# A change to a kernel

A Trainium2 kernel in raw Bass. Each change is traced through the code before it is run; then its result is given, and at the end why.

## The inputs

The reference program's inputs, by name, type and shape:

~~~text
x: float32 [3125, 256]
src: int32 [100000]
dst: int32 [100000]
edge_weight: float32 [100000]
L0_gnn_W: float32 [2, 256, 256]
L0_gnn_attn_l: float32 [2, 256]
L0_gnn_attn_r: float32 [2, 256]
L0_gnn_bias: float32 [2, 256]
L0_ffn_Wg: float32 [256, 8]
L0_ffn_bg: float32 [8]
L0_ffn_W1: float32 [8, 256, 512]
L0_ffn_b1: float32 [8, 512]
L0_ffn_W2: float32 [8, 512, 256]
L0_ffn_b2: float32 [8, 256]
L1_ffn_W_gat: float32 [256, 16]
L1_ffn_att_src: float32 [4, 4]
L1_ffn_att_dst: float32 [4, 4]
L1_ffn_b_gat: float32 [16]
L1_ffn_ln_gamma: float32 [16]
L1_ffn_ln_beta: float32 [16]
L1_ffn_W1: float32 [4, 256, 512]
L1_ffn_b1: float32 [4, 512]
L1_ffn_W2: float32 [4, 512, 256]
L1_ffn_b2: float32 [4, 256]
L1_ffn_edge_index: int32 [2, 65536]
L2_gnn_W_nb: float32 [256, 256]
L2_gnn_b_nb: float32 [256]
L2_gnn_W_self: float32 [256, 256]
L2_gnn_b_self: float32 [256]
L2_ffn_router_w1: float32 [256, 128]
L2_ffn_router_b1: float32 [128]
L2_ffn_router_w2: float32 [128, 6]
L2_ffn_router_b2: float32 [6]
L2_ffn_expert_w1: float32 [6, 256, 256]
L2_ffn_expert_b1: float32 [6, 256]
L2_ffn_expert_w2: float32 [6, 256, 256]
L2_ffn_expert_b2: float32 [6, 256]
L2_ffn_expert_w3: float32 [6, 256, 256]
L2_ffn_expert_b3: float32 [6, 256]
L3_gnn_W: float32 [256, 8, 32]
L3_gnn_att_src: float32 [8, 32]
L3_gnn_att_dst: float32 [8, 32]
L3_gnn_bias: float32 [256]
L3_ffn_router_w: float32 [8, 256]
L3_ffn_w1: float32 [8, 256, 256]
L3_ffn_b1: float32 [8, 256]
L3_ffn_w2: float32 [8, 256, 256]
L3_ffn_b2: float32 [8, 256]
~~~

## The kernel

This version passes the check below. Parts that the changes do not touch are left out, as marked.

~~~python
from contextlib import ExitStack, contextmanager
import concourse.bass as bass
from concourse import mybir
ALU = mybir.AluOpType
ACT = mybir.ActivationFunctionType
F32 = mybir.dt.float32
I32 = mybir.dt.int32
BF16 = mybir.dt.bfloat16
U32 = mybir.dt.uint32
AX = mybir.AxisListType.X
P = 128
D = 256
# ... lines 13 to 16 left out
SLOTS = 8
# ... lines 18 to 36 left out
    def sb(self, name, shape, dt=F32):
        return self.stack.enter_context(self.nc.sbuf_tensor(f"{self.name}_{name}", shape, dt))
    def sem(self, name):
        s = self.nc.alloc_semaphore(f"{self.name}_{name}")
        self.sems.append(s)
        return s
# ... lines 43 to 49 left out
class Ahead:
    def __init__(self, nc, stack, name, w_in, b_in, w_out, b_out):
        self.E, self.HT = w_in.shape[0], w_in.shape[2] // P
        E, HT = self.E, self.HT
        sb = lambda n, shape: stack.enter_context(nc.sbuf_tensor(f"{name}_{n}", shape, F32))
        self.w1, self.w2 = sb("w1", [P, E, KT, HT * P]), sb("w2", [P, E, HT, D])
        self.b1, self.b2 = sb("b1", [P, E, HT]), sb("b2", [P, E, D])
        self.landed, self.count = nc.alloc_semaphore(f"{name}_landed"), 3 + E
# ... lines 58 to 65 left out
class Chain:
    def __init__(self, eng, sem):
        self.eng, self.sem, self.n = eng, sem, 0
# ... lines 69 to 72 left out
    def add(self, ins):
        self.n += 1
        ins.then_inc(self.sem, 1)
    def join(self):
        self.eng.wait_ge(self.sem, self.n)
    def restart(self):
        self.eng.sem_clear(self.sem)
# ... lines 80 to 104 left out
        sb = lambda n, shape, dt=F32: st.sb(f"{self.tag}_{n}", shape, dt)
        sem = lambda n: st.sem(f"{self.tag}_{n}")
# ... lines 107 to 135 left out
def build_graphs(nc, c, m, g, weight, weights_main, wide_row, setting, x):
# ... lines 137 to 143 left out
    first, second = (nc.dram_tensor(f"main_{n}", (P * F + HALO, 2), I32, kind="Internal").ap() for n in ("first", "second"))
    ranks = nc.dram_tensor("gate_ranks", (P * NT, 1), I32, kind="Internal").ap()
    with stage(nc, "graphs") as st:
        sb, sem = st.sb, st.sem
# ... lines 148 to 191 left out
        ps = c.psum
# ... lines 193 to 217 left out
        with nc.Block() as block:
# ... lines 219 to 241 left out
            def _(sp):
# ... lines 243 to 257 left out
                rows_of(m, m.tmp_i, weight)
# ... lines 259 to 758 left out
def prepare(nc, c, name, src, weights, width, norm=True, bias=None, attend=None, transposed=False,
            hidden=None, rows=None, own=None, xn_rows=False, scores=None, neighbours=None, keep_xt=False, add=False, ready=None, lead=False, place=None, kept_rows=None, keep_xn=False, row_bias=None, rectify=False, plus=None, xn_to=None, ahead=None, extremes=None):
    NB = c.NT // U
    H = attend[0] if attend else 0
# ... lines 763 to 769 left out
    with stage(nc, name) as st:
        sb, sem = st.sb, st.sem
# ... lines 772 to 790 left out
        stored, spread, hidden_in, hidden_out = (sem(n) for n in ("stored", "spread", "hidden_in", "hidden_out"))
        warmed, warm = sb("warmed", [P, 1]), sem("warm")
        ps = c.psum
# ... lines 794 to 808 left out
        if ready is None and not transposed:
            if hidden:
                loads.append((w[:, 0, 0:width], weights))
            else:
                loads += [(w[:, k, V:V + width], weights[:, k, :]) for k in range(KT)]
        if transposed:
            for a in range(2):
                loads.append((raw[:, a, :, :], weights[a].rearrange("(k p) n -> p k n", p=P)))
# ... lines 817 to 827 left out
        with nc.Block() as block:
            @block.sync
            def _(sp):
                with nc.allow_non_contiguous_dma(reason="small weights, loaded once"):
# ... lines 832 to 1019 left out
            def _(pool):
# ... lines 1021 to 1024 left out
                for t in range(c.NT):
# ... lines 1026 to 1029 left out
                    pool.indirect_dma_start(
                        out=rows[:, :], out_offset=bass.IndirectOffsetOnAxis(ap=c.node[:, t:t + 1].bitcast(U32), axis=0),
                        in_=row, in_offset=None, bounds_check=last_node, oob_is_err=False).then_inc(spread, 16)
                    if place is not None:
                        pool.indirect_dma_start(
                            out=own[:, :], out_offset=bass.IndirectOffsetOnAxis(ap=place[:, t:t + 1].bitcast(U32), axis=0),
                            in_=row, in_offset=None, bounds_check=last_place, oob_is_err=False).then_inc(spread, 16)
                pool.wait_ge(spread, (16 if place is None else 32) * c.NT)
def count_neighbours(nc, c, name, table, base_row, counts):
# ... lines 1039 to 1045 left out
    with stage(nc, name) as st:
        sb, sem = st.sb, st.sem
# ... lines 1048 to 1059 left out
        chain_sem, sized, spread, known = (sem(n) for n in ("chain", "sized", "spread", "known"))
# ... lines 1061 to 1065 left out
        ps = c.psum
# ... lines 1067 to 1086 left out
        with nc.Block() as block:
# ... lines 1088 to 1153 left out
            def _(pe):
# ... lines 1155 to 1157 left out
                pe.matmul(ps[:, 6, 0:(PAIRS + 1) * 3], c.ones[0:1, :], wide[:, :, :].rearrange("o i k -> o (i k)"), start=True, stop=True).then_inc(spread, 1)
# ... lines 1159 to 1194 left out
            def _(dve):
# ... lines 1196 to 1210 left out
                dve.wait_ge(spread, 1)
# ... lines 1212 to 1293 left out
def attend_dense(nc, c, name, counts, rows, own_rows, out, clear, per_tile):
# ... lines 1295 to 1303 left out
    with stage(nc, name) as st:
        sb, sem = st.sb, st.sem
# ... lines 1306 to 1326 left out
        diagonal, spread, lifted, joined = (sem(n) for n in ("diagonal", "spread", "lifted", "joined"))
        weighed, multiplied = (sem(n) for n in ("weighed", "multiplied"))
        lowered, scaled, factored, faded, finished = (sem(n) for n in ("lowered", "scaled", "factored", "faded", "finished"))
        ps = c.psum
# ... lines 1331 to 1346 left out
        with nc.Block() as block:
# ... lines 1348 to 1379 left out
            def _(act):
                act.wait_ge(warm, 1)
                act.activation(warmed[:, :], warmed[:, :], ACT.Exp)
# ... lines 1383 to 1395 left out
                def lift(b, g, q, first):
                    n = b * NG + g
                    if q == 0 and first:
                        when(act, c, spread, b + 1)
# ... lines 1400 to 1411 left out
                def fades(b, g):
                    when(act, c, lowered, b * NG + g + 1)
                    act.activation(fade[:, :, :], fade[:, :, :], ACT.Exp).then_inc(scaled, 1)
                def older(b, g, size):
# ... lines 1416 to 1419 left out
                def group(b, g, first=False, last=False):
# ... lines 1421 to 1427 left out
                    if not first:
                        older(b, g - 1, G)
                with act.Fori(0, bands) as b:
                    for k in range(2):
                        when(act, c, apart, b * 2 + k + 1)
                        part = factors[:, 2:6, :] if k == 0 else factors[:, 0:2, :]
                        act.activation(part, part, ACT.Exp).then_inc(raised, 1)
# ... lines 1435 to 1444 left out
                    older(b, NG - 1, LAST)
            @block.tensor
            def _(pe):
# ... lines 1448 to 1453 left out
                def spreads(b):
# ... lines 1455 to 1458 left out
                    pe.matmul(spread_too, c.ones[:, :], diag[:, 0:G, :].rearrange("p k n -> p (k n)"), start=True, stop=True).then_inc(spread, 1)
# ... lines 1460 to 1637 left out
def attend_features(nc, c, name, counts, base_row, rows, own, neighbours, ends, out, state):
# ... lines 1639 to 1642 left out
    SPAN, EXACT, PARTS, OPEN = 60.0, 256, 3, 2
    assert HI == Q * QH and KT == 2
    assert tuple(state.shape) == (NG * G * P, ST)
    with stage(nc, name) as st:
        sb, sem = st.sb, st.sem
# ... lines 1648 to 1665 left out
        ended, flipped, gapped, gap_flipped, squared, spread = (sem(n) for n in ("ended", "flipped", "gapped", "gap_flipped", "squared", "spread"))
# ... lines 1667 to 1671 left out
        ps = c.psum
# ... lines 1673 to 1682 left out
        def groups(eng, b, body, first=0):
# ... lines 1684 to 1688 left out
        with nc.Block() as block:
# ... lines 1690 to 1735 left out
            def _(act):
                act.sem_inc(stored, 32)
                act.wait_ge(warm, 1)
                act.activation(warmed[:, :], warmed[:, :], ACT.Exp)
                bands = bands_of(act)
                with act.Fori(0, bands) as b:
# ... lines 1742 to 1758 left out
                    act.activation(dist[:, :, :], dist[:, :, :], ACT.Exp).then_inc(raised, 1)
                    for q in range(Q):
# ... lines 1761 to 1767 left out
                        if q + 1 < Q:
                            when(act, c, apart, b * Q + (q + 2))
                            act.activation(dist[:, :, :], dist[:, :, :], ACT.Exp).then_inc(raised, 1)
# ... lines 1771 to 1773 left out
                    def group(b, g, n):
                        opening = isinstance(g, int) and g < OPEN
                        more = not (isinstance(g, int) and g == NG - 1)
                        if more and not opening:
# ... lines 1778 to 1780 left out
                        act.activation(scale[:, 0:n, :], scale[:, 0:n, :], ACT.Exp).then_inc(scaled, 1)
                        if opening:
# ... lines 1783 to 1795 left out
            def _(pe):
# ... lines 1797 to 1807 left out
                pe.matmul(ps[:, 6, 0:D], c.ones[:, :], diag[:, :, :].rearrange("p k n -> p (k n)"), start=True, stop=True).then_inc(spread, 1)
# ... lines 1809 to 1831 left out
            def _(dve):
# ... lines 1833 to 1873 left out
                dve.wait_ge(spread, 1)
# ... lines 1875 to 1933 left out
                        ch.join()
                        ch.add(dve.tensor_tensor(den, den, new_den, ALU.add))
                        ch.add(dve.tensor_tensor(new_num, new_num, agg, ALU.add))
                        ch.join()
                        ch.add(dve.tensor_scalar(h, den, 0.0, None, ALU.is_gt))
                        ch(dve.tensor_scalar(new_den, den, 1e-37, None, ALU.max))
                        ch(dve.reciprocal(new_den, new_den))
                        ch.add(dve.tensor_tensor(agg, new_num, new_den, ALU.mult))
                        ch(dve.tensor_scalar(s, h, -1.0, 1.0, ALU.mult, ALU.add))
                        ch(dve.tensor_tensor(new_num, s, own_x, ALU.mult))
                        ch(dve.tensor_tensor(agg, agg, new_num, ALU.add))
                        ch.add(dve.tensor_tensor(x, x, agg, ALU.add))
                        ch(dve.tensor_scalar(h, h, -0.5, -2.0 * FLOOR, ALU.add, ALU.mult))
                        ch(dve.tensor_tensor(peak, t, h, ALU.min))
                        dve.sem_inc(finished, 1)
                    groups(dve, b, finish)
                    ch.restart()
                    ch(dve.tensor_scalar(level[:, :], level[:, :], 1.0, None, ALU.add))
                    ch(dve.tensor_tensor(turnover[:, :], level[:, :], levels[:, :], ALU.is_ge))
                    ch.add(dve.scalar_tensor_tensor(upper[:, :], turnover[:, :], -SPAN, upper[:, :], ALU.mult, ALU.add))
                    ch.add(dve.scalar_tensor_tensor(lower[:, :], turnover[:, :], -SPAN, lower[:, :], ALU.mult, ALU.add))
                    ch(dve.tensor_scalar(turnover[:, :], turnover[:, :], -1.0, 1.0, ALU.mult, ALU.add))
                    ch(dve.tensor_tensor(level[:, :], level[:, :], turnover[:, :], ALU.mult))
                    ch(dve.tensor_scalar(cut[:, 0:1], level[:, :], float(EXACT), float(EXACT), ALU.mult, ALU.add))
                ch.restart()
class Stream:
    def __init__(self, c, table, base_row):
        self.base_row, self.columns = base_row, table.shape[1]
        self.table, self.NT = table, c.NT
    def total(self, eng):
        return eng.value_load(self.base_row[0:1, self.NT:self.NT + 1], min_val=1, max_val=self.columns - 4 * WIDE)
    def rounds(self, total):
        return (total + RING * SLOTS) // (RING * SLOTS)
    def octet(self, o):
        return self.table[:, bass.ds(o * SLOTS, SLOTS)]
    def bounds(self, eng, t):
        begins = eng.value_load(self.base_row[0:1, bass.ds(t, 1)], min_val=0, max_val=self.columns - 4 * WIDE)
        ends = eng.value_load(self.base_row[0:1, bass.ds(t + 1, 1)], min_val=SLOTS, max_val=self.columns - 4 * WIDE)
        return begins, ends
def fill_masks(dve, ch, c, masks):
    row = c.iota[:, 0:SLOTS].unsqueeze(2).broadcast_to([P, SLOTS, SLOTS])
    slot = c.iota[:, 0:SLOTS].unsqueeze(1).broadcast_to([P, SLOTS, SLOTS])
    ch.add(dve.tensor_tensor(masks[:, 0, :, :], slot, row, ALU.is_lt))
    ch.add(dve.tensor_tensor(masks[:, 1, :, :], slot, row, ALU.is_ge))
    ch.add(dve.memset(masks[:, 2, :, :], 0.0))
    ch.join()
    ch(dve.tensor_scalar(masks[:, 0:2, :, :], masks[:, 0:2, :, :], FLOOR, None, ALU.mult))
def mask_of(masks, row, H):
    return masks[:, :, :, :].rearrange("p k r j -> p (k r j)")[:, bass.ds(row * SLOTS, SLOTS)].unsqueeze(2).broadcast_to([P, SLOTS, H])
def closing_row(ends, o):
    return SLOTS + ends % SLOTS + (ends // SLOTS - o + 65535) // 65536 * SLOTS
def attend_heads_beside_experts(nc, c, name, table, base_row, rows, H, bias, tiny, router, w_in, b_in, w_out, b_out, out):
    DH = D // H
    VW = H * (DH + 1)
    RW = D + H
    E, HT = w_in.shape[0], w_in.shape[2] // P
    G, ADDED = 4, SLOTS
    SIZES = (1,) + (G,) * ((c.NT - 1) // G)
    FIRST = [sum(SIZES[:g]) for g in range(len(SIZES))]
    stream = Stream(c, table, base_row)
    assert HT == 2 and E == 2 * G and sum(SIZES) == c.NT
    with stage(nc, name) as st:
        sb, sem = st.sb, st.sem
        idx = sb("idx", [P, RING, SLOTS], I32)
        got = sb("got", [P, RING * SLOTS * RW])
        e, d = sb("e", [P, SLOTS + 1, H]), sb("d", [P, SLOTS + 1, H])
        rows_v = sb("v", [P, 2, SLOTS, H, DH + 1])
        masks, nobody = sb("masks", [P, 3, SLOTS, SLOTS]), sb("nobody", [1, RW])
        top, rden = sb("top", [P, H]), sb("rden", [P, H])
        acc, flat = sb("acc", [P, H, DH + 1]), sb("flat", [P, D])
        bias_all = sb("bias", [P, D])
        w1, w2, wr = sb("w1", [P, E, KT, HT * P]), sb("w2", [P, E, HT, D]), sb("wr", [P, KT, E])
        b1, b2 = sb("b1", [P, E, HT]), sb("b2", [E, D])
        g_now, g_turned = sb("g_now", [P, G, E]), sb("g_turned", [E, G, P])
        h = sb("h", [P, 2, HT, G * P])
        stats, moments, rstd, xn = sb("stats", [P, G, 6]), sb("moments", [P, G, 2]), sb("rstd", [P, G]), sb("xn", [P, G, D])
        xt = sb("xt", [P, G, KT, P])
        s, t1, oh1, oh2 = (sb(n, [P, G, E]) for n in ("s", "t1", "oh1", "oh2"))
        m1, m2, i1, u, z, g1, g2 = (sb(n, [P, G]) for n in ("m1", "m2", "i1", "u", "z", "g1", "g2"))
        warmed, warm = sb("warmed", [P, 1]), sem("warm")
# ... lines 2014 to 2027 stand in the diff
            def attend(t, *halves):
                begins, ends = stream.bounds(eng, t)
                tile(t, begins, ends, lambda half: steps(halves[half]))
            def steps(listed):
                for k, g, size in listed:
                    step(k, g, size)
            def pair(place, g, size, before):
                return ([(place + 2 * G, g - 1, before)] if before and place < 4 else []) + [(place, g, size)]
            attend(0, [], [])
            for j in range(G):
                attend(1 + j, pair(2 * j, 0, 1, 0), pair(2 * j + 1, 0, 1, 0))
            for j in range(G):
                attend(1 + G + j, pair(2 * j, 1, G, 1), pair(2 * j + 1, 1, G, 1))
            last = len(SIZES) - 1
            with eng.Fori(3, last + 1) as i:
                for j in range(G):
                    attend((i - 1) * G + (j + 1), pair(2 * j, i - 1, G, G), pair(2 * j + 1, i - 1, G, G))
            for k in range(4):
                steps([(8 + k, last - 1, G), (k, last, G)])
            steps([(k, last, G) for k in range(4, 12)])
        first_of = lambda g, size: 0 if size == 1 else (g - 1) * G + 1
        buffer = lambda o: got[:, bass.ds((o % RING) * (SLOTS * RW), SLOTS * RW)].rearrange("p (s w) -> p s w", w=RW)
        weighed_rows = lambda o: rows_v[:, bass.ds(o % 2, 1), :, :, :].rearrange("p o s h d -> p (o s) h d")
        totals = ps[:, 6, 0:VW]
        with nc.Block() as block:
            @block.sync
            def _(sp):
                rounds = stream.rounds(stream.total(sp))
                def load(o, a):
                    sp.dma_start(idx[:, a, :], stream.octet(o)).then_inc(idx_in[a], 16)
                for a in range(RING):
                    load(a, a)
                sp.wait_ge(blank, 2)
                sp.dma_start(rows[c.N:c.N + 1, :], nobody[:, :]).then_inc(blank_in, 16)
                sp.dma_start(bias_all[:, :], bias.rearrange("(o n) -> o n", o=1).broadcast_to([P, D])).then_inc(loaded, 16)
                with nc.allow_non_contiguous_dma(reason="biases, one column per block"):
                    sp.dma_start(w1[:, :, :, :], w_in.rearrange("e (k p) n -> p e k n", p=P)).then_inc(weights_in, 16)
                    sp.dma_start(w2[:, :, :, :], w_out.rearrange("e (k p) n -> p e k n", p=P)).then_inc(weights_in, 16)
                    for k in range(KT):
                        sp.dma_start(wr[:, k, :], router[:, k, :]).then_inc(weights_in, 16)
                    for x in range(E):
                        sp.dma_start(b1[:, x, :], b_in[x, :].rearrange("(k p) -> p k", p=P)).then_inc(weights_in, 16)
                    sp.dma_start(b2[:, :], b_out).then_inc(weights_in, 16)
                with sp.Fori(0, rounds) as q:
                    for a in range(RING):
                        when(sp, c, gathered[a], (q + 1) * (16 * SLOTS))
                        sp.sem_inc(arrived, 1)
                        load(q * RING + (RING + a), a)
                for a in range(RING):
                    when(sp, c, idx_in[a], rounds * 16 + 16)
            @block.gpsimd
            def _(pool):
                rounds = stream.rounds(stream.total(pool))
                last_node, last_row = pool.to_reg(c.N - 1), pool.to_reg(c.N)
                pool.wait_ge(blank_in, 16)
                with pool.Fori(0, rounds) as q:
                    for a in range(RING):
                        when(pool, c, idx_in[a], (q + 1) * 16)
                        when(pool, c, freed, q * RING + (a + 1))
                        for k in range(SLOTS):
                            at = (a * SLOTS + k) * RW
                            pool.indirect_dma_start(
                                out=got[:, at:at + RW], out_offset=None, in_=rows[:, :],
                                in_offset=bass.IndirectOffsetOnAxis(ap=idx[:, a, k:k + 1].bitcast(U32), axis=0),
                                bounds_check=last_row, oob_is_err=False).then_inc(gathered[a], 16)
                for g, size in enumerate(SIZES):
                    pool.wait_ge(added, 1 + (g + 1) * E)
                    for t in range(FIRST[g], FIRST[g] + size):
                        pool.indirect_dma_start(
                            out=out[:, :], out_offset=bass.IndirectOffsetOnAxis(ap=c.node[:, t:t + 1].bitcast(U32), axis=0),
                            in_=c.x[:, t * D:(t + 1) * D], in_offset=None, bounds_check=last_node, oob_is_err=False).then_inc(stored, 16)
                pool.wait_ge(stored, 16 * c.NT)
            @block.scalar
            def _(act):
                act.wait_ge(warm, 1)
# ... lines 2103 to 2120 stand in the diff
                    for m in range(HT):
                        when(act, c, product, turn * HT + (m + 1))
                        act.activation(h[:, x % 2, m, 0:size * P], ps[:, m, 0:size * P], ACT.Gelu,
                                       bias=b1[:, x, m:m + 1]).then_inc(hidden, 1)
                def step(k, g, size):
                    if k == 0:
                        when(act, c, varied, g + 1)
                        act.activation(rstd[:, 0:size], rstd[:, 0:size], ACT.Sqrt).then_inc(rooted, 1)
                    if k == 2:
                        when(act, c, flipped, g + 1)
                        for q in range(-(-size // 2)):
                            n = min(2, size - 2 * q)
                            ins = act.activation(xt[:, 2 * q:2 * q + n, :, :].rearrange("p u k n -> p (u k n)"), ps[:, 4 + q, 0:n * D], ACT.Copy)
                        ins.then_inc(turned, 1)
                    if k == 3:
                        when(act, c, gate_shifted, g + 1)
                        act.activation(t1[:, 0:size, :], t1[:, 0:size, :], ACT.Exp).then_inc(gate_exped, 1)
                    if k == 5:
                        when(act, c, g_flipped, g + 1)
                        act.activation(g_turned[:, 0:size, :].rearrange("e t n -> e (t n)"), ps[0:E, 5, 0:size * P], ACT.Copy).then_inc(g_copied, 1)
                    if 3 <= k < 3 + E:
                        gelus(g * E + (k - 3), k - 3, size)
                tiles(act, tile, step)
            @block.tensor
            def _(pe):
                pe.sem_inc(used, 2)
                pe.wait_ge(weights_in, 16 * n_loads)
                def sums(o):
                    pe.wait_ge(valued, 1)
                    pe.sem_clear(valued)
                    rows_now = weighed_rows(o)
                    for k in range(ADDED):
                        ins = pe.matmul(totals, c.ident[:, :], rows_now[:, k, :, :].rearrange("p h d -> p (h d)"),
                                        start=(k == 0), stop=(k == ADDED - 1))
                    ins.then_inc(summed, 1)
                def tile(t, begins, ends, at):
                    sums(begins // SLOTS)
                    at(0)
                    with pe.Fori(begins // SLOTS + 1, ends // SLOTS + 1) as o:
                        sums(o)
                    at(1)
                def transposes(g, size):
                    when(pe, c, normed, g + 1)
                    when(pe, c, bias_added, g + 1)
                    for j in range(size):
                        for k in range(KT):
                            ins = pe.transpose(ps[:, 4 + j // 2, (j % 2) * D + k * P:(j % 2) * D + (k + 1) * P],
                                               xn[:, j, k * P:(k + 1) * P], c.ident[:, :])
                    ins.then_inc(flipped, 1)
                def scores(g, size):
                    when(pe, c, turned, g + 1)
                    for j in range(size):
                        for k in range(KT):
                            ins = pe.matmul(logits[:, j, :], xt[:, j, k, :], wr[:, k, :], start=(k == 0), stop=(k == KT - 1))
                    ins.then_inc(scored, 1)
                def products(turn, x, size):
                    for m in range(HT):
                        when(pe, c, hidden, turn * HT + (m + 1))
                        for k in range(KT):
                            ins = pe.matmul(ps[:, m, 0:size * P], w1[:, x, k, m * P:(m + 1) * P], xt[:, 0:size, k, :],
                                            start=(k == 0), stop=(k == KT - 1))
                        ins.then_inc(product, 1)
                def outputs(turn, x, size):
                    when(pe, c, added, turn + 1)
                    when(pe, c, hidden, turn * HT + 2 * HT)
                    for j in range(size):
                        for m in range(HT):
                            ins = pe.matmul(ps[:, 2 + j // 2, (j % 2) * D:(j % 2 + 1) * D], h[:, x % 2, m, j * P:(j + 1) * P],
                                            w2[:, x, m, :], start=(m == 0), stop=(m == HT - 1))
                    ins.then_inc(used, 1)
                def gates_turned(g, size):
                    when(pe, c, gated, g + 1)
                    for j in range(size):
                        ins = pe.transpose(ps[0:E, 5, j * P:(j + 1) * P], g_now[:, j, :], c.ident[:, :])
                    ins.then_inc(g_flipped, 1)
                def weighted_biases(g, size):
                    when(pe, c, g_copied, g + 1)
                    for j in range(size):
                        ins = pe.matmul(ps[:, 4 + j // 2, (j % 2) * D:(j % 2 + 1) * D], g_turned[:, j, :], b2[:, :], start=True, stop=True)
                    ins.then_inc(biased, 1)
                def step(k, g, size):
                    if k == 1:
                        transposes(g, size)
                    if k == 4:
                        gates_turned(g, size)
                    if k == 6:
                        weighted_biases(g, size)
                    if k == 2:
                        scores(g, size)
                    if 2 <= k < 2 + E:
                        products(g * E + (k - 2), k - 2, size)
                    if 3 <= k < 3 + E:
                        outputs(g * E + (k - 3), k - 3, size)
                tiles(pe, tile, step)
            @block.vector
            def _(dve):
                ch = Chain(dve, chain_sem)
                dve.memset(warmed[:, :], 0.0).then_inc(warm, 1)
# ... lines 2219 to 2224 stand in the diff
                dve.wait_ge(loaded, 16)
# ... lines 2226 to 2233 stand in the diff
                    ch(dve.tensor_tensor(e[:, 0:SLOTS, :], buffer(o)[:, :, D:RW], er, ALU.add))
                    if row is not None:
                        ch(dve.tensor_tensor(e[:, 0:SLOTS, :], e[:, 0:SLOTS, :], mask_of(masks, row, H), ALU.add))
                    ch(dve.scalar_tensor_tensor(e[:, 0:SLOTS, :], e[:, 0:SLOTS, :], SLOPE, e[:, 0:SLOTS, :], ALU.mult, ALU.max))
                    ch(dve.tensor_reduce(top[:, :], e[:, :, :].rearrange("p s h -> p h s"), AX, ALU.max))
                    if not opening:
                        dve.wait_ge(exped, 1)
                        dve.sem_clear(exped)
                    ch(dve.tensor_tensor(d[:, :, :], e[:, :, :], top[:, :].unsqueeze(1).broadcast_to([P, SLOTS + 1, H]), ALU.subtract))
                    dve.sem_inc(shifted, 1)
                    ch.add(dve.tensor_copy(e[:, SLOTS, :], top[:, :]))
                def values_of(o, opening, closing, shared=False):
                    rows_now = weighed_rows(o)
# ... lines 2247 to 2262 stand in the diff
                    dve.sem_clear(summed)
                    ch(dve.tensor_tensor(acc[:, :, :], by_head(totals), acc[:, :, :], ALU.add))
                def tile(t, begins, ends, at):
                    ch.restart()
                    ch.add(dve.memset(e[:, SLOTS, :], START))
                    ch.add(dve.memset(acc[:, :, :], 0.0))
                    ch.join()
                    first, last = begins // SLOTS, ends // SLOTS
                    scores_of(t, first, begins % SLOTS, True)
                    scores_of(t, first + 1, None, False)
                    values_of(first, True, None)
                    ch.restart()
                    at(0)
                    with dve.Fori(first + 2, last) as o:
                        ch.restart()
                        scores_of(t, o, None, False)
                        values_of(o - 1, False, None)
                    ch.restart()
                    scores_of(t, last, SLOTS + ends % SLOTS, False)
                    values_of(last - 1, False, None)
                    ch.restart()
                    values_of(last, False, 1, shared=True)
                    ch.restart()
                    at(1)
                    add_sums()
                    ch(dve.tensor_scalar(rden[:, :], acc[:, :, DH], tiny, None, ALU.add))
                    ch(dve.reciprocal(rden[:, :], rden[:, :]))
                    ch(dve.tensor_tensor(by_head(flat[:, :]), acc[:, :, 0:DH], spread(rden[:, :], DH), ALU.mult))
                    ch(dve.tensor_tensor(flat[:, :], flat[:, :], bias_all[:, :], ALU.add))
                    target = c.x[:, bass.ds(t * D, D)]
                    ch(dve.scalar_tensor_tensor(target, flat[:, :], 0.0, target, ALU.max, ALU.add))
                def moments_of(g, size):
                    for j in range(size):
                        ch.add(dve.bn_stats(stats[:, j, :], c.x[:, bass.ds((first_of(g, size) + j) * D, D)]))
                    ch.join()
                    for j in range(size):
                        ch.add(dve.bn_aggr(moments[:, j, :], stats[:, j, :]))
                    ch.join()
                    ch(dve.tensor_scalar(rstd[:, 0:size], moments[:, 0:size, 1], LN_EPS, None, ALU.add))
                    dve.sem_inc(varied, 1)
                def normal_rows(g, size):
                    when(dve, c, rooted, g + 1)
                    ch(dve.reciprocal(rstd[:, 0:size], rstd[:, 0:size]))
                    for j in range(size):
                        ch.add(dve.tensor_scalar(xn[:, j, :], c.x[:, bass.ds((first_of(g, size) + j) * D, D)], moments[:, j, 0:1],
                                                 rstd[:, j:j + 1], ALU.subtract, ALU.mult))
                    ch.join()
                    dve.sem_inc(normed, 1)
                    whole = c.x[:, bass.ds(first_of(g, size) * D, size * D)]
                    ch(dve.tensor_tensor(whole, whole, xn[:, 0:size, :].rearrange("p u d -> p (u d)"), ALU.add))
                def gate_of(g, size):
                    io = c.iota[:, 0:E].unsqueeze(1).broadcast_to([P, size, E])
                    sp3 = lambda ap: ap.unsqueeze(2).broadcast_to([P, size, E])
                    s_, t1_, a_, b_ = (v[:, 0:size, :] for v in (s, t1, oh1, oh2))
                    m1_, m2_, i1_, u_, z_, g1_, g2_ = (v[:, 0:size] for v in (m1, m2, i1, u, z, g1, g2))
                    when(dve, c, scored, g + 1)
                    ch(dve.tensor_reduce(m1_, logits[:, 0:size, :], AX, ALU.max))
                    ch(dve.tensor_tensor(t1_, logits[:, 0:size, :], sp3(m1_), ALU.subtract))
                    dve.sem_inc(gate_shifted, 1)
                    when(dve, c, gate_exped, g + 1)
                    ch(dve.tensor_reduce(u_, t1_, AX, ALU.add))
                    ch(dve.reciprocal(z_, u_))
                    ch(dve.tensor_tensor(s_, t1_, sp3(z_), ALU.mult))
                    def best(m, oh):
                        ch(dve.tensor_reduce(m, s_, AX, ALU.max))
                        ch(dve.tensor_tensor(t1_, s_, sp3(m), ALU.is_lt))
                        ch(dve.tensor_scalar(t1_, t1_, float(E), None, ALU.mult))
                        ch(dve.tensor_tensor(t1_, t1_, io, ALU.add))
                        ch(dve.tensor_reduce(i1_, t1_, AX, ALU.min))
                        ch(dve.tensor_tensor(oh, io, sp3(i1_), ALU.is_equal))
                    best(m1_, a_)
                    ch(dve.scalar_tensor_tensor(s_, a_, FLOOR, s_, ALU.mult, ALU.add))
                    best(m2_, b_)
                    ch(dve.tensor_tensor(u_, m2_, m1_, ALU.add))
                    ch(dve.tensor_scalar(u_, u_, 1e-12, None, ALU.max))
                    ch(dve.reciprocal(z_, u_))
                    ch.add(dve.tensor_tensor(g1_, m1_, z_, ALU.mult))
                    ch.add(dve.tensor_tensor(g2_, m2_, z_, ALU.mult))
                    ch.join()
                    ch.add(dve.tensor_tensor(a_, a_, sp3(g1_), ALU.mult))
# ... lines 2343 to 2377 left out
def attend_beside_experts(nc, c, name, table, base_row, rows, own_rows, bias, tiny, place, agg, ahead, y, state):
    H, DH = 4, 4
    VW = H * DH
# ... lines 2381 to 2390 left out
    with stage(nc, name) as st:
        sb, sem = st.sb, st.sem
# ... lines 2393 to 2404 left out
        both, part = sb("both", [P, H + VW]), sb("part", [P, VW])
        den, acc = both[:, 0:H], both[:, H:H + VW]
# ... lines 2407 to 2411 left out
        chain_sem, loaded, arrived, freed = (sem(n) for n in ("chain", "loaded", "arrived", "freed"))
# ... lines 2413 to 2415 left out
        shifted, weighed, closed, kept, placed = (sem(n) for n in ("shifted", "weighed", "closed", "kept", "placed"))
        product, hidden, used, emptied, y_out = (sem(n) for n in ("product", "hidden", "used", "emptied", "y_out"))
        ps = c.psum
# ... lines 2419 to 2422 left out
        with nc.Block() as block:
            @block.sync
            def _(sp):
# ... lines 2426 to 2443 left out
                sp.dma_start(by_gate.rearrange("(t p) w -> p t w", p=P), found[:, :].rearrange("p (t w) -> p t w", w=VW)).then_inc(kept, 16)
            @block.gpsimd
            def _(pool):
# ... lines 2447 to 2449 left out
                with pool.Fori(0, rounds) as q:
                    for a in range(RING):
                        when(pool, c, idx_in[a], (q + 1) * 16)
                        when(pool, c, freed, q * RING + (a + 1))
# ... lines 2454 to 2460 left out
                pool.wait_ge(kept, 16)
# ... lines 2462 to 2495 left out
            def _(act):
# ... lines 2497 to 2500 left out
                act.activation(warmed[:, :], warmed[:, :], ACT.Exp)
                act.wait_ge(opened, 1)
                act.activation(gaps[:, :, :, :], gaps[:, :, :, :], ACT.Exp).then_inc(opened_exp, 1)
                act.wait_ge(freshened, 2)
                act.dma_start(state.rearrange("(t p) w -> p t w", p=P), fresh[:, :].unsqueeze(1).broadcast_to([P, state.shape[0] // P, 3 * D])).then_inc(begun, 16)
                def attend_tile(t, at):
                    def exponentials():
                        act.wait_ge(shifted, 1)
                        act.sem_clear(shifted)
                        act.activation(p[:, :, :], d[:, :, :], ACT.Exp).then_inc(weighed, 1)
# ... lines 2511 to 2542 left out
            def _(dve):
# ... lines 2544 to 2549 left out
                dve.sem_inc(freed, RING)
# ... lines 2551 to 2560 left out
                over_heads = lambda ap: ap.unsqueeze(3).broadcast_to([P, c.NT, H, DH])
# ... lines 2562 to 2580 left out
                for r in range(c.NT // U):
                    turn_of = slice(r * U, (r + 1) * U)
                    ch(dve.tensor_tensor(heads_of(sums[:, turn_of, :]), heads_of(own_h[:, turn_of, :]),
                                             gaps[:, 0, turn_of, :].unsqueeze(3).broadcast_to([P, U, H, DH]), ALU.mult))
                    ch(dve.tensor_tensor(heads_of(own_h[:, turn_of, :]), heads_of(last_h[:, turn_of, :]),
                                         gaps[:, 1, turn_of, :].unsqueeze(3).broadcast_to([P, U, H, DH]), ALU.mult))
                ch(dve.tensor_tensor(sums, sums, own_h, ALU.add))
                by_head = lambda ap: ap.rearrange("p (h d) -> p h d", h=H)
                spread = lambda ap: ap.unsqueeze(2).broadcast_to([P, H, DH])
# ... lines 2590 to 2600 left out
                def tile(t, beside):
# ... lines 2602 to 2607 left out
                    def edges(o, row):
# ... lines 2609 to 2615 left out
                        dve.sem_inc(shifted, 1)
                        ch(dve.tensor_copy(e[:, SLOTS, :], top[:, :]))
                        dve.wait_ge(weighed, 1)
                        dve.sem_clear(weighed)
                        ch.add(dve.tensor_tensor(v[:, :, :].rearrange("p s (h d) -> p s h d", h=H),
                                                 buffer(o, 0, VW).rearrange("p s (h d) -> p s h d", h=H),
                                                 p[:, 0:SLOTS, :].unsqueeze(3).broadcast_to([P, SLOTS, H, DH]), ALU.mult))
                        ch.add(dve.tensor_tensor(by_head(acc), by_head(acc), spread(p[:, SLOTS, :]), ALU.mult))
# ... lines 2624 to 2628 left out
                        ch.add(dve.tensor_tensor(acc, acc, part[:, :], ALU.add))
# ... lines 2630 to 2633 left out
                    with dve.Fori(begins // SLOTS + 1, ends // SLOTS + 1) as o:
                        dve.sem_inc(freed, 1)
# ... lines 2636 to 2639 left out
                    ch(dve.tensor_tensor(by_head(acc), by_head(acc), spread(rden[:, :]), ALU.mult))
                    ch(dve.tensor_tensor(found[:, bass.ds(t * VW, VW)], acc, bias_all[:, :], ALU.add))
# ... lines 2642 to 2647 left out
def combine(nc, c, name, y, E):
    C = U
    turns = c.NT // C
    DEEP = 4
    with stage(nc, name) as st:
        sb, sem = st.sb, st.sem
        y_sb = [sb(f"y_{a}", [P, C, D]) for a in range(DEEP)]
        landed, freed = [sem(f"landed_{a}") for a in range(DEEP)], sem("freed")
        chain_sem = sem("chain")
        assert E == DEEP
        with nc.Block() as block:
            def load(eng, i, a):
                when(eng, c, freed, i * DEEP + (a + 1))
# ... lines 2661 to 2672 left out
            def _(dve):
                ch = Chain(dve, chain_sem)
                dve.sem_inc(freed, DEEP)
                with dve.Fori(0, turns) as i:
                    ch.restart()
                    for a in range(DEEP):
# ... lines 2679 to 2684 left out
                        dve.sem_inc(freed, 1)
                ch.restart()
class WeightRows:
    def __init__(self, st, c, setting, t, room=ENTRY):
        sb = st.sb
# ... lines 2690 to 2700 left out
    def fetch(self, pool):
        n = pool.value_load(self.set.wide_row[0:1, 0:1], min_val=1, max_val=self.chunks)
        last_entry = pool.to_reg(self.last)
        with pool.Fori(0, n) as b:
            when(pool, self.c, self.asked, b + 1)
            for tile, source in ((self.raw, self.set.entries), (self.raw_w, self.set.weights)):
# ... lines 2707 to 2769 left out
def gate(nc, c, name, E, mode, agg=None, gamma=None, beta=None):
    NT = c.NT
    with stage(nc, name) as st:
        sb, sem = st.sb, st.sem
        s, t1, oh1, oh2 = (sb(n, [P, NT, E]) for n in ("s", "t1", "oh1", "oh2"))
        m1, m2, i1, u, z, w1, w2 = (sb(n, [P, NT]) for n in ("m1", "m2", "i1", "u", "z", "w1", "w2"))
        chain_sem, shifted, exped, loaded = sem("chain"), sem("shifted"), sem("exped"), sem("loaded")
# ... lines 2777 to 2784 left out
        with nc.Block() as block:
# ... lines 2786 to 2791 left out
            def _(dve):
                ch = Chain(dve, chain_sem)
                if agg is not None:
# ... lines 2795 to 2803 left out
                    dve.sem_inc(shifted, 1)
                    dve.wait_ge(exped, 1)
# ... lines 2806 to 2815 left out
                if mode in ("softmax2", "normalised"):
                    ch(dve.tensor_reduce(m1[:, :], s[:, :, :], AX, ALU.max))
                    ch(dve.tensor_tensor(t1[:, :, :], s[:, :, :], sp3(m1[:, :]), ALU.subtract))
                    dve.sem_inc(shifted, 1)
                    dve.wait_ge(exped, 1)
# ... lines 2821 to 2837 left out
                if mode in ("softmax", "softmax2"):
                    ch(dve.tensor_tensor(u[:, :], m2[:, :], m1[:, :], ALU.subtract))
                    dve.sem_inc(shifted, 1)
                    dve.wait_ge(exped, 2)
# ... lines 2842 to 2854 left out
            def _(act):
                n = 0
                if agg is not None:
                    n += 1
                    act.wait_ge(shifted, n)
                    act.activation(z[:, :], z[:, :], ACT.Sqrt).then_inc(exped, 1)
                if mode in ("softmax2", "normalised"):
                    n += 1
                    act.wait_ge(shifted, n)
                    act.activation(t1[:, :, :], t1[:, :, :], ACT.Exp).then_inc(exped, 1)
                if mode in ("softmax", "softmax2"):
                    n += 1
                    act.wait_ge(shifted, n)
                    act.activation(u[:, :], u[:, :], ACT.Exp).then_inc(exped, 1)
def route_experts(nc, c, name, E, two_softmax, func, layers, routed, done, setting=None):
# ... lines 2870 to 2882 left out
    with stage(nc, name) as st:
        sb, sem = st.sb, st.sem
        s, t1, oh1, oh2, both, rank, cum_a, cum_b = (sb(n, [P, NT, E]) for n in ("s", "t1", "oh1", "oh2", "both", "rank", "cum_a", "cum_b"))
# ... lines 2886 to 2903 left out
        chain_sem, loaded, shifted, exped = (sem(n) for n in ("chain", "loaded", "shifted", "exped"))
# ... lines 2905 to 2913 left out
        ps = c.psum
# ... lines 2915 to 2929 left out
        with nc.Block() as block:
# ... lines 2931 to 2974 left out
            def _(act):
                if two_softmax:
                    act.wait_ge(shifted, 1)
                    act.activation(t1[:, :, :], t1[:, :, :], ACT.Exp).then_inc(exped, 1)
# ... lines 2979 to 2983 left out
                if two_softmax:
                    act.wait_ge(shifted, 2)
                    act.activation(u[:, :], u[:, :], ACT.Exp).then_inc(exped, 1)
# ... lines 2987 to 3050 left out
            def _(dve):
# ... lines 3052 to 3056 left out
                if two_softmax:
                    ch(dve.tensor_reduce(m1[:, :], s[:, :, :], AX, ALU.max))
                    ch(dve.tensor_tensor(t1[:, :, :], s[:, :, :], sp3(m1[:, :]), ALU.subtract))
                    dve.sem_inc(shifted, 1)
                    dve.wait_ge(exped, 1)
# ... lines 3062 to 3134 left out
                if two_softmax:
                    ch(dve.tensor_tensor(u[:, :], m2[:, :], m1[:, :], ALU.subtract))
                    dve.sem_inc(shifted, 1)
                    dve.wait_ge(exped, 2)
# ... lines 3139 to 3176 left out
                for t in range(NT if two_softmax else 0):
# ... lines 3178 to 3180 left out
                    for weight, rows in ((w1, c.xt), (w2, got)):
                        mine = rows[:, t * D:(t + 1) * D]
                        ch(dve.scalar_tensor_tensor(target, mine, weight[:, t:t + 1], target, ALU.mult, ALU.add))
                ch.join()
def gnn_transformer_kernel(nc, a, out):
# ... lines 3186 to 3192 left out
    with ExitStack() as ctx:
        def sb(name, shape, dt=F32):
            return ctx.enter_context(nc.sbuf_tensor(name, shape, dt))
# ... lines 3196 to 3201 left out
        c.ident, c.before, c.ones = sb("ident", [P, P]), sb("before", [P, P]), sb("ones", [P, P])
        c.iota, iota_i = sb("iota", [P, D]), sb("iota_i", [P, D], I32)
        base_main, base_gate = sb("base_main", [1, NT + 1], I32), sb("base_gate", [1, NT + 1], I32)
        c.psum = ctx.enter_context(nc.psum_tensor("ps", [P, 8, 512], F32))
# ... lines 3206 to 3210 left out
        c.first = sb("first", [P, 2, 2])
# ... lines 3212 to 3243 left out
        setting.entries, setting.weights = entries_main, weights_main
# ... lines 3245 to 3305 left out
~~~

## The check

Each version is built for the chip and then run in the instruction-level simulator with its race detector on. The run must end, and the outputs must be finite and agree with the reference within bounds. A version can fail by a data race, a semaphore race, a deadlock, NaN or inf, wrong values, a read of memory that it has not written, or a refusal by the build. The simulator fills memory that was never written with NaN and refuses most reads of bytes that still belong to an earlier tile. The race detector takes semaphore waits and drains, with what follows from them, as order. Queue order serves between TensorE's matmuls and transposes, except in the row-tile case below; on another engine it does not order a compute instruction's write after an earlier compute instruction's read, whatever the distance. It also counts as data races, when nothing orders them, two engines on one PSUM bank and 32-partition quadrant, reads included; two matmuls from different row tiles of one tiling mode into one bank and quadrant; and two Pool instructions in which different Q7 cores both read or both write the same 16 partitions, the cores being counted from each operand's start partition. A wait on an engine's compute instruction covers its earlier compute instructions. Most reads of SBUF or PSUM bytes last written under another tensor's name are refused, padding included.

## Change 1, to the kernel above

~~~diff
--- before.py
+++ after.py
@@ -2014,14 +2014,15 @@
         chain_sem, loaded, weights_in, arrived = (sem(n) for n in ("chain", "loaded", "weights_in", "arrived"))
         idx_in = [sem(f"idx_in_{a}") for a in range(RING)]
         gathered = [sem(f"got_{a}") for a in range(RING)]
-        shifted, exped, freed, valued, summed = (sem(n) for n in ("shifted", "exped", "freed", "valued", "summed"))
+        shifted, exped, released, freed, valued, summed = (sem(n) for n in ("shifted", "exped", "released", "freed", "valued", "summed"))
         blank, blank_in = sem("blank"), sem("blank_in")
-        p_kept = sb("p_kept", [P, 2, SLOTS + 1, H])
+        older = sb("older", [P, H])
         varied, rooted, normed, flipped, turned = (sem(n) for n in ("varied", "rooted", "normed", "flipped", "turned"))
         scored, gate_shifted, gate_exped, gated = (sem(n) for n in ("scored", "gate_shifted", "gate_exped", "gated"))
         g_flipped, g_copied, biased, bias_added = (sem(n) for n in ("g_flipped", "g_copied", "biased", "bias_added"))
         product, hidden, used, added, stored = (sem(n) for n in ("product", "hidden", "used", "added", "stored"))
         ps = c.psum
+        p = ps[:, 7, 0:(SLOTS + 1) * H].rearrange("p (s h) -> p s h", h=H)
         logits = ps[:, 4, 0:G * E].rearrange("p (t e) -> p t e", e=E)
         n_loads = 3 + KT + E
         def tiles(eng, tile, step):
@@ -2103,18 +2104,19 @@
                 act.activation(warmed[:, :], warmed[:, :], ACT.Exp)
                 act.sem_inc(hidden, HT)
                 act.wait_ge(weights_in, 16 * n_loads)
-                kept = lambda o: p_kept[:, bass.ds(o % 2, 1), :, :].rearrange("p o s h -> p (o s) h")
-                def weights(o):
+                def weights():
                     act.wait_ge(shifted, 1)
                     act.sem_clear(shifted)
-                    act.activation(kept(o), d[:, :, :], ACT.Exp).then_inc(exped, 1)
+                    act.wait_ge(released, 1)
+                    act.sem_clear(released)
+                    act.activation(p, d[:, :, :], ACT.Exp).then_inc(exped, 1)
                 def tile(t, begins, ends, at):
                     first, last = begins // SLOTS, ends // SLOTS
-                    weights(first)
-                    weights(first + 1)
+                    weights()
+                    weights()
                     at(0)
                     with act.Fori(first + 2, last + 1) as o:
-                        weights(o)
+                        weights()
                     at(1)
                 def gelus(turn, x, size):
                     when(act, c, used, turn + 1)
@@ -2219,6 +2221,7 @@
                 dve.memset(nobody[:, 0:D], 0.0).then_inc(blank, 1)
                 dve.memset(nobody[:, D:RW], FLOOR).then_inc(blank, 1)
                 dve.sem_inc(freed, RING)
+                dve.sem_inc(released, 1)
                 fill_masks(dve, ch, c, masks)
                 dve.sem_inc(added, 1)
                 dve.sem_inc(bias_added, 1)
@@ -2226,8 +2229,6 @@
                 ch.restart()
                 by_head = lambda ap: ap.rearrange("p (h d) -> p h d", h=H)
                 spread = lambda ap, n: ap.unsqueeze(2).broadcast_to([P, H, n])
-                kept = lambda o: p_kept[:, bass.ds(o % 2, 1), 0:SLOTS, :].rearrange("p o s h -> p (o s) h")
-                kept_last = lambda o: p_kept[:, bass.ds(o % 2, 1), SLOTS, :].rearrange("p o h -> p (o h)")
                 def scores_of(t, o, row, opening):
                     when(dve, c, arrived, o + 1)
                     er = c.er[:, bass.ds(t * 8, H)].unsqueeze(1).broadcast_to([P, SLOTS, H])
@@ -2247,16 +2248,19 @@
                     if closing is not None:
                         dve.wait_ge(exped, closing)
                         dve.sem_clear(exped)
-                    weight = kept(o)
+                    weight = p[:, 0:SLOTS, :]
+                    if not opening:
+                        ch.add(dve.tensor_copy(older[:, :], p[:, SLOTS, :]))
                     ch.add(dve.tensor_copy(rows_now[:, :, :, DH], weight))
                     ch.add(dve.tensor_tensor(rows_now[:, :, :, 0:DH], buffer(o)[:, :, 0:D].rearrange("p s (h d) -> p s h d", h=H),
                                              weight.unsqueeze(3).broadcast_to([P, SLOTS, H, DH]), ALU.mult))
                     ch.join()
+                    dve.sem_inc(released, 1)
                     if not shared:
                         dve.sem_inc(freed, 1)
                     if not opening:
                         add_sums()
-                        ch(dve.tensor_tensor(acc[:, :, :], acc[:, :, :], spread(kept_last(o), DH + 1), ALU.mult))
+                        ch(dve.tensor_tensor(acc[:, :, :], acc[:, :, :], spread(older[:, :], DH + 1), ALU.mult))
                     dve.sem_inc(valued, 1)
                 def add_sums():
                     dve.wait_ge(summed, 1)
~~~

### Trace

1. Hunks in order.
 - Hunk 1 allocates semaphore `released`, drops SBUF `p_kept` [P, 2, SLOTS+1, H], adds SBUF `older` [P, H], and defines `p` as a view of PSUM bank 7, columns 0 to (SLOTS+1)*H.
 - Hunk 2 (ACT): `weights()` loses its octet index, waits on and clears `released`, and writes `p` instead of half o % 2.
 - Hunk 3 (DVE setup): `dve.sem_inc(released, 1)`.
 - Hunk 4 (DVE): the `kept` and `kept_last` lambdas go.
 - Hunk 5 (`values_of`): reads weights from `p`, copies row SLOTS to `older` when not opening, increments `released` after `ch.join()`, and scales `acc` by `older`.

2. Legality and size of the new operands. `c.er[:, bass.ds(t * 8, H)]` gives each tile a stride of 8, so for H = 8 `p` has 9*8 = 72 fp32 columns, 288 bytes of a 2048-byte bank. `p[:, 0:SLOTS, :]` is [P, 8, H], the shape of the removed `kept(o)`, and row SLOTS is [P, H] like `older`. ACT writes fp32 to PSUM, and DVE reads fp32 from it. The Trainium skill's PSUM page states that a VectorE instruction takes at most one tensor input from PSUM. The product has `buffer(o)` (a view of SBUF `got`) and `weight` in PSUM, hence one; the two copies have one each; the `acc` multiply now reads `acc` and `older`, both in SBUF. SBUF shrinks: 2*9*H floats go, H come. Legal.

3. Does anyone else in this stage use bank 7? Printed PE outputs: `ps[:, m]` with m in 0..1; `ps[:, 2 + j // 2]` with j < 4, so banks 2 and 3; `ps[:, 4 + j // 2]`, banks 4 and 5; gates in `ps[0:E, 5]`; `logits` in bank 4; `totals` in bank 6. ACT reads banks 0, 1, 4 and 5 outside `weights`. Bank 7 belongs to `p` alone in the printed lines. Lines 2343 to 2377 are left out; they are unchanged. Only ACT writes against DVE reads remain to be ordered there.

4. First tile, first trips. DVE sets `released` = 1. `scores_of(t, first, ..., True)` writes `d`, then `shifted` = 1. ACT waits for `shifted`, clears it, waits for `released` >= 1, clears it to 0, writes `p` for `first`, then `exped` = 1. `scores_of(first + 1)` waits for `exped`, clears it, writes the new `d`, and sets `shifted` = 1. ACT takes this and clears it, then stops at `released` = 0. `values_of(first, True, None)` reads `p` while ACT stands still. Could ACT overwrite the one buffer before both reads end? `ch.join()` waits for the copy and the product before `dve.sem_inc(released, 1)`; then ACT writes the weights of first+1. The read after write is covered by the `exped` wait in `scores_of(first + 1)`, ahead of `values_of(first)`.

5. A middle trip, `o`. `scores_of(o)` waits for `exped` from o-1, so `p` holds o-1; it rewrites `d` only then, so the delayed ACT read of `d` has also ended. `shifted` = 1, and ACT clears it and holds at `released`. `values_of(o - 1, False, None)` copies row SLOTS to `older`, reads rows 0..7, joins, releases. ACT may now overwrite `p` with o. The later multiply of `acc` reads `older` and not `p`, so the overwrite touches nothing still needed. The content matches the former `kept_last(o - 1)`: row SLOTS of the same octet, taken before overwriting.

6. Is `older` itself safe? The first read of it is in `values_of(first + 1)`, whose copy is covered by the join before `add_sums`. Its next write comes a trip later. The previous multiply was issued through `ch(...)`, and `Chain.__call__` is in omitted lines 69 to 72; the printed uses feed each `ch(...)` result straight to the next instruction, so it joins. Even on the count alone, the multiply is in the chain and precedes later `ch(...)` calls in `scores_of`. The opening call skips both copy and multiply. Closed by the chain waits.

7. Last trip and tile boundary. `scores_of(last)` leads ACT to `shifted` cleared and held; `values_of(last - 1)` releases; ACT writes `p` for `last`. `values_of(last, False, 1, shared=True)` waits for `exped` >= 1, clears it, reads, and releases. The increment is outside `if not shared`, so `released` is 1 at tile end, as at the start. Counts for first = 0, last = 4: ACT runs 2 + 3 = 5 `weights()`, DVE runs `values_of` for 0, then 1 and 2 in the loop (o = 2, 3), then 3 and 4: 5. Each tile consumes and produces 5.

8. Can the clear of `released` lose or meet a wrong increment? Each DVE increment follows a wait on `exped`, which the activation raises on completion, and the activation comes after ACT's clear. So no increment can come before the previous clear, and the value never exceeds 1. The initial increment stands alone before the first clear. The same argument holds for `shifted`: it is cleared before the activation, and its next increment follows an `exped` wait, including across tiles through `closing` = 1.

9. Can the new wait close a cycle with `at(0)` and `at(1)`? ACT's second `weights()` precedes its `at(0)` and needs `values_of(first)`, which DVE issues before its own `at(0)`; that call has no `add_sums`. ACT's last `weights()` precedes `at(1)` and needs the release in `values_of(last - 1)`, issued before that call's `add_sums()` wait. PE's `sums(first)` needs only `valued` from DVE, and its later sums follow `at(0)` as DVE's do. ACT's step work is required by later releases of the same tile through DVE's `at(0)` and through PE's, and ACT reaches its own `at(0)` after its second weights. No cycle.

10. First-read and name check. `p` bytes lie under `ps` and ACT writes all 9 rows from `d`, itself all 9 rows, before DVE reads; the removed lambdas have no remaining use in the printed lines. One further semaphore cannot be totalled from the print.

11. Forecast: no fault follows from the printed code. The riskiest access is ACT's rewrite of the single bank-7 `p` against DVE's reads; `ch.join()` followed by `dve.sem_inc(released, 1)` and ACT's `act.wait_ge(released, 1)` closes it. The version is expected to pass with slightly less overlap.

Verdict before the run: it passes the check (chance of passing: 93 in 100).

### Result

The version passed the check. It also gave the right result on a Trainium2 chip.

## Why change 1 passed

A near version failed with a data race:

~~~text
PsumBankConflict: PSUM bank conflict (core 0): DVE READ(ps) and the earlier Activation WRITE(ps) both use PSUM bank 7, partitions 0-31, and nothing orders them: the earlier instruction is Activation instruction #2294 and engine DVE is only synchronized with Activation instructions through #2293.
Prior Instruction I-27591 : ACT Activation out=[dt.float32@ps_set:R[Activation_tmp_27589][[4096, 128], [1, 72]]] in=[dt.float32@l3a_d_set:[[72, 128], [1, 72]], 0, 1, 0] func=ActivationFunctionType.Exp  update:S[l3a_exped]++1
[cut]
~~~

From that version to this one:

~~~diff
--- before.py
+++ after.py
@@ -2015,6 +2015,7 @@
         idx_in = [sem(f"idx_in_{a}") for a in range(RING)]
         gathered = [sem(f"got_{a}") for a in range(RING)]
-        shifted, exped, freed, valued, summed = (sem(n) for n in ("shifted", "exped", "freed", "valued", "summed"))
+        shifted, exped, released, freed, valued, summed = (sem(n) for n in ("shifted", "exped", "released", "freed", "valued", "summed"))
         blank, blank_in = sem("blank"), sem("blank_in")
+        older = sb("older", [P, H])
         varied, rooted, normed, flipped, turned = (sem(n) for n in ("varied", "rooted", "normed", "flipped", "turned"))
         scored, gate_shifted, gate_exped, gated = (sem(n) for n in ("scored", "gate_shifted", "gate_exped", "gated"))
@@ -2022,5 +2023,5 @@
         product, hidden, used, added, stored = (sem(n) for n in ("product", "hidden", "used", "added", "stored"))
         ps = c.psum
-        p_kept = ps[:, 7, 0:2 * (SLOTS + 1) * H].rearrange("p (o s h) -> p o s h", o=2, h=H)
+        p = ps[:, 7, 0:(SLOTS + 1) * H].rearrange("p (s h) -> p s h", h=H)
         logits = ps[:, 4, 0:G * E].rearrange("p (t e) -> p t e", e=E)
         n_loads = 3 + KT + E
@@ -2104,16 +2105,17 @@
                 act.sem_inc(hidden, HT)
                 act.wait_ge(weights_in, 16 * n_loads)
-                kept = lambda o: p_kept[:, bass.ds(o % 2, 1), :, :].rearrange("p o s h -> p (o s) h")
-                def weights(o):
+                def weights():
                     act.wait_ge(shifted, 1)
                     act.sem_clear(shifted)
-                    act.activation(kept(o), d[:, :, :], ACT.Exp).then_inc(exped, 1)
+                    act.wait_ge(released, 1)
+                    act.sem_clear(released)
+                    act.activation(p, d[:, :, :], ACT.Exp).then_inc(exped, 1)
                 def tile(t, begins, ends, at):
                     first, last = begins // SLOTS, ends // SLOTS
-                    weights(first)
-                    weights(first + 1)
+                    weights()
+                    weights()
                     at(0)
                     with act.Fori(first + 2, last + 1) as o:
-                        weights(o)
+                        weights()
                     at(1)
                 def gelus(turn, x, size):
@@ -2220,4 +2222,5 @@
                 dve.memset(nobody[:, D:RW], FLOOR).then_inc(blank, 1)
                 dve.sem_inc(freed, RING)
+                dve.sem_inc(released, 1)
                 fill_masks(dve, ch, c, masks)
                 dve.sem_inc(added, 1)
@@ -2227,6 +2230,4 @@
                 by_head = lambda ap: ap.rearrange("p (h d) -> p h d", h=H)
                 spread = lambda ap, n: ap.unsqueeze(2).broadcast_to([P, H, n])
-                kept = lambda o: p_kept[:, bass.ds(o % 2, 1), 0:SLOTS, :].rearrange("p o s h -> p (o s) h")
-                kept_last = lambda o: p_kept[:, bass.ds(o % 2, 1), SLOTS, :].rearrange("p o h -> p (o h)")
                 def scores_of(t, o, row, opening):
                     when(dve, c, arrived, o + 1)
@@ -2248,14 +2249,17 @@
                         dve.wait_ge(exped, closing)
                         dve.sem_clear(exped)
-                    weight = kept(o)
+                    weight = p[:, 0:SLOTS, :]
+                    if not opening:
+                        ch.add(dve.tensor_copy(older[:, :], p[:, SLOTS, :]))
                     ch.add(dve.tensor_copy(rows_now[:, :, :, DH], weight))
                     ch.add(dve.tensor_tensor(rows_now[:, :, :, 0:DH], buffer(o)[:, :, 0:D].rearrange("p s (h d) -> p s h d", h=H),
                                              weight.unsqueeze(3).broadcast_to([P, SLOTS, H, DH]), ALU.mult))
                     ch.join()
+                    dve.sem_inc(released, 1)
                     if not shared:
                         dve.sem_inc(freed, 1)
                     if not opening:
                         add_sums()
-                        ch(dve.tensor_tensor(acc[:, :, :], acc[:, :, :], spread(kept_last(o), DH + 1), ALU.mult))
+                        ch(dve.tensor_tensor(acc[:, :, :], acc[:, :, :], spread(older[:, :], DH + 1), ALU.mult))
                     dve.sem_inc(valued, 1)
                 def add_sums():
~~~

The riskiest spot is ACT's rewrite of `p` in PSUM bank 7 while DVE still reads it. ACT's next write is held by `act.wait_ge(released, 1)`, and DVE raises `released` only after `ch.join()` has covered the copy to `older`, the copy of `weight` and the product. In the other direction DVE reads `p` only after a wait on `exped`, and ACT cannot start another write before the release. So the two engines alternate on the bank.

The near version kept two halves of bank 7, `p_kept = ps[:, 7, 0:2 * (SLOTS + 1) * H]`. Different columns do not help: the check, and the Trainium skill's PSUM page, count two engines on one bank and 32-partition quadrant. There ACT waited only on `shifted`, so it could write octet o while `values_of(o - 1)` read the other half. The message shows this: an Exp of 72 columns, #2294, against a DVE READ synchronized only through #2293. The DVE instruction is cut; it is likely a read in `values_of`.

`older` matters too: the `acc` multiply comes after the release, and now reads SBUF instead of bank 7. The passing kernel before the change held `p_kept` in SBUF, where the two halves are separate bytes.

The trace in hindsight. The forecast was right. Steps 4 and 5 decided it: `released` holds ACT until the join, and `older` takes the late read off the bank. Step 10 leaves open whether the kernel's semaphores still fit with one more, since allocations in the left-out lines cannot be counted; the build accepted it. The fallback in step 6, that the multiply "precedes later `ch(...)` calls in `scores_of`", does not cover the last pair: only `ch.restart()` stands between `values_of(last - 1)` and `values_of(last)`, so there the join inside `ch(...)` must order the multiply before the next copy into `older`. Step 6 rested on the left-out lines of `Chain.__call__` for the join inside `ch(...)`; step 3 left bank 7 open in the left-out end of the stage. The pass settles both doubts, and the build's acceptance of the PSUM view, for the simulator; the chip run gave the right result.

To carry over. When a double buffer shared by two engines moves from SBUF into one PSUM bank, check that every read by one engine is ordered against every write by the other for the whole bank and quadrant, including late reads after the release.
